# A change to a kernel

A Trainium2 kernel in raw Bass. Each change is traced through the code before it is run; then its result is given, and at the end why.

## The inputs

From the reference program:

~~~python
kernel_name = 'mk_adaln_d1_jaxref_r4_69b49a'
~~~

The reference program's inputs, by name, type and shape:

~~~text
L0_attn_out: float32 [4, 2048, 256]
L0_attn_Ww: float32 [256, 256]
L0_attn_Wr: float32 [256, 256]
L0_attn_decay: float32 [4]
L0_attn_log_alpha: float32 [4]
L0_ffn_w1_w: float32 [1024, 256]
L0_ffn_w1_s: float32 [1024]
L0_ffn_w2_w: float32 [1024, 256]
L0_ffn_w2_s: float32 [1024]
L0_ffn_h1_w: float32 [1024, 1024]
L0_ffn_h1_s: float32 [1024]
L0_ffn_h2_w: float32 [1024, 1024]
L0_ffn_h2_s: float32 [1024]
L0_ffn_w3_w: float32 [256, 1024]
L0_ffn_w3_s: float32 [256]
L0_c: float32 [4, 256]
L0_wmod: float32 [256, 1536]
~~~

## The kernel

This version passes the check below. Parts that the changes do not touch are left out, as marked.

~~~python
from contextlib import ExitStack
import numpy as np
import concourse.bass as bass
from concourse import mybir
F32 = mybir.dt.float32
F32R = mybir.dt.float32r
I32 = mybir.dt.int32
ACT = mybir.ActivationFunctionType
ALU = mybir.AluOpType
AX = mybir.AxisListType
P = 128
B, T, D = 4, 2048, 256
H, DH, C = 4, 64, 64
# ... lines 14 to 23 stand in the diff
EPS = 1e-5
# ... lines 25 to 31 left out
STAGES = 4
EARLY = 2 * STAGES
# ... lines 34 to 42 left out
def constants():
# ... lines 44 to 59 left out
        c[:, CO_BLK + k] = j[:, 0] // HB == k
# ... lines 61 to 67 stand in the diff
    pow_dram = nc.dram_tensor("decay_powers", (H, P), F32, kind="Internal").ap()
    with ExitStack() as ctx:
        def sb(name, shape, dt=F32, c=ctx):
            return c.enter_context(nc.sbuf_tensor(name, [P] + list(shape), dt))
        def sem(name):
            return ctx.enter_context(nc.semaphore(name))
        def sems(name, n):
            return [sem(f"{name}{i}") for i in range(n)]
        duo = [ctx.enter_context(nc.psum_tensor(f"duo{i}", [P, 2, 512], F32)) for i in range(2)]
        solo = [ctx.enter_context(nc.psum_tensor(f"solo{i}", [P, 512], F32)) for i in range(2)]
        mlp = [ctx.enter_context(nc.psum_tensor(f"mlp{i}", [P, 512], F32)) for i in range(2)]
        w_hi = sb("w_hi", [BLOCKS, P], F32R)
        wv_sb = sb("wv_sb", [KT, D])
# ... lines 81 to 87 stand in the diff
        level_mask = sb("level_mask", [LEVELS, 2, H // 2, C])
        intra_mask = sb("intra_mask", [2, NB, H // 2, C])
        head_decay = sb("head_decay", [H // 2, 2, C])
        tail_decay = sb("tail_decay", [H])
# ... lines 92 to 101 stand in the diff
        act_hi = [sb(f"act_hi{i}", [HK, TOK], F32R) for i in range(2)]
        act_lo = [sb(f"act_lo{i}", [HK, TOK], F32R) for i in range(2)]
        slot_diff = sb("slot_diff", [SLOTS])
        any_diff = sb("any_diff", [1])
# ... lines 106 to 112 stand in the diff
        silu_done, mod_full, mod_spread, col_full = sem("silu_done"), sem("mod_full"), sem("mod_spread"), sem("col_full")
        pool_done = sem("pool_done")
        def load_slot(sp, u):
            if u >= STAGES:
                sp.wait_ge(diff_done, u - STAGES + 1)
            sp.dma_start(wst[u % STAGES][:], wts[u]).then_inc(wst_in[u % STAGES], 16)
        def high_part(act, u):
            act.wait_ge(wst_in[u % STAGES], 16 * (u // STAGES + 1))
            act.copy(w_hi[:, SLOT * u:SLOT * (u + 1), :], wst[u % STAGES][:].rearrange("p (b n) -> p b n", n=P)).then_inc(hi_done, 1)
        def differs(dve, u):
            dve.wait_ge(hi_done, u + 1)
            if u > 0:
                dve.wait_ge(diff_done, u)
            dve.scalar_tensor_tensor(diff[:], wst[u % STAGES][:], 1.0,
                                     w_hi[:, SLOT * u:SLOT * (u + 1), :].bitcast(F32).rearrange("p b n -> p (b n)"),
                                     ALU.mult, ALU.not_equal, accum_out=slot_diff[:, u:u + 1]).then_inc(diff_done, 1)
        with ExitStack() as tmp:
            wmod_sb = sb("wmod_sb", [KT, 6 * D], F32, tmp)
# ... lines 131 to 137 stand in the diff
            NPAIR = H // 2
            dec = sb("dec", [NPAIR + H + NPAIR], F32, tmp)
            gam = sb("gam", [NPAIR + H + NPAIR], F32, tmp)
# ... lines 141 to 144 left out
            DEC_PAIR, DEC_ALL, DEC_ALPHA = slice(0, NPAIR), slice(NPAIR, NPAIR + H), slice(NPAIR + H, NPAIR + H + NPAIR)
            with nc.Block() as block:
                @block.sync
# ... lines 148 to 154 stand in the diff
                    sp.dma_start(wst[1][:], wts[1]).then_inc(wst_in[1], 16)
                    sp.wait_ge(pow_out, 16)
                    for c in range(2):
                        shifted = bass.AP(pow_dram.tensor, pow_dram.offset, [[1, C], [P, H], [1, C]])
                        sp.dma_start(hank[half(c)], shifted).then_inc(pow_in, 16)
# ... lines 160 to 164 left out
                def _(act):
# ... lines 166 to 170 left out
                    act.wait_ge(c_in, 2 * 16)
# ... lines 172 to 181 stand in the diff
                    pool.wait_ge(const_in, 16)
                    pool.tensor_scalar(edec[:, 0:NPAIR + H], dec[:, 0:NPAIR + H], -1.0, None, ALU.mult).then_inc(pool_done, 1)
                    pool.tensor_copy(edec[:, DEC_ALPHA], dec[:, DEC_ALPHA]).then_inc(pool_done, 1)
                    pool.memset(chunk_decay[:], float(C)).then_inc(pool_done, 1)
                    pool.wait_ge(pool_done, 3)
                    pool.tensor_tensor(gam[:], con[:, CO_E:CO_E + 1].to_broadcast([P, 2 * NPAIR + H]), edec[:], ALU.pow).then_inc(exp_ready, 1)
                    pool.wait_ge(gamma_ready, 1)
# ... lines 189 to 198 stand in the diff
                    dve.tensor_scalar(gam[:, 0:NPAIR + H], gam[:, 0:NPAIR + H], 1.0, None, ALU.add).then_inc(gamma_mid, 1)
# ... lines 200 to 202 left out
                    dve.tensor_copy(pow_row_sb[0:H, :], solo[1][0:H, 0:P]).then_inc(pow_row, 1)
# ... lines 204 to 240 left out
                    for u in range(2):
                        differs(dve, u)
                    modulation()
# ... lines 244 to 253 stand in the diff
                def _(pe):
                    pe.wait_ge(pow_ready, 1)
                    pe.transpose(solo[1][0:H, 0:P], powers[:], con[:, CO_ID:CO_ID + P]).then_inc(pow_turned, 1)
# ... lines 257 to 265 left out
                    mm.then_inc(col_full, 1)
                    pe.wait_ge(pow_in, 32)
                    flat = hank[:].rearrange("p h n -> p (h n)")
# ... lines 269 to 280 stand in the diff
def main(nc, ctx, sb, sem, sems, env):
    (x, wts, out, duo, solo, mlp, w_hi, wv_sb, wr_sb, con, scale_sb, ca1, sa, ga, gbs, cb1, sbm, level_mask, intra_mask,
     head_decay, tail_decay, chunk_decay, minus_half, flag_i, state, rT, xin, last, act_hi, act_lo, slot_diff, any_diff, row_diff) = (env[k] for k in (
# ... lines 284 to 286 left out
    x_in, const_in, diff_done, flag_col, flag_row, flag_max, flag_set, load_slot, high_part, differs = (env[k] for k in (
        "x_in", "const_in", "diff_done", "flag_col", "flag_row", "flag_max", "flag_set", "load_slot", "high_part", "differs"))
    ident = con[:, CO_ID:CO_ID + P]
    st1 = sb("st1", [NB, 6])
    mv1 = sb("mv1", [NB, 2])
    ve1 = sb("ve1", [NB])
    rstd1 = sb("rstd1", [NB])
# ... lines 294 to 298 left out
    gah = sb("gah", [NB, D])
    base = sb("base", [NB, D])
    hT = sb("hT", [KT, NB, P])
    v = sb("v", [NB, D])
# ... lines 303 to 309 stand in the diff
    inv_t = sb("inv_t", [2 * NP, HB])
    invT = sb("invT", [2, NP, C])
    mi = sb("mi", [2 * NP, HB])
    vn = sb("vn", [NP, 2, DH])
    o_state = sb("o_state", [NP, P])
    oT = sb("oT", [NP, P])
# ... lines 316 to 321 left out
    h2 = sb("h2", [KT, NB, P])
# ... lines 323 to 330 left out
    h_mid, h_ready, sq_ready, ss_ready = sem("h_mid"), sem("h_ready"), sem("sq_ready"), sem("ss_ready")
    ss_floor, rinv_ready, r_ready, gah_ready, base_ready = (sem(k) for k in (
        "ss_floor", "rinv_ready", "r_ready", "gah_ready", "base_ready"))
    hT_full, hT_ready, rT_full, rT_carry, rT_ready = (sem(k) for k in ("hT_full", "hT_ready", "rT_full", "rT_carry", "rT_ready"))
    v_full, v_ready, kg_ready = sem("v_full"), sem("v_ready"), sem("kg_ready")
    keys_in, last_in = sem("keys_in"), sem("last_in")
    gram_full, intra_ready, rg_ready = sem("gram_full"), sem("intra_ready"), sem("rg_ready")
    near_ready, gram_ready, silu_loaded = sems("near_ready", 2), sems("gram_ready", 2), sem("silu_loaded")
# ... lines 339 to 346 stand in the diff
    h2T_full, h2_ready, xh_ready, xl_ready = sem("h2T_full"), sem("h2_ready"), sem("xh_ready"), sem("xl_ready")
    l_full, l_act, l_ready = sems("l_full", 3), sems("l_act", 3), sems("l_ready", 3)
    prod_ready, l1_hi = sem("prod_ready"), sem("l1_hi")
    y_full, y_mid, y_ready = sems("y_full", NB), sems("y_mid", NB), sem("y_ready")
    y_out = sem("y_out")
    w_in = sem("w_in")
# ... lines 353 to 361 stand in the diff
        mixed += [next(next_layer) for _ in range(fill)] + [item]
    mixed += list(next_layer) + [("norm2", 0)]
    def put_after(item, *new):
        at = mixed.index(item) + 1
# ... lines 366 to 371 stand in the diff
    slot_at = {layers[(len(layers) - 4) * i // (SLOTS - EARLY)]: EARLY + i for i in range(SLOTS - EARLY)}
    def walk(part, now_on, pre=None, split=None):
        has_att, has_mlp, has_y, has_next = now_on
        for name, k in mixed:
            if name == "y":
                if has_y:
                    part(name, k)
            elif name in ("l1", "l2", "l3", "ln2"):
                if has_mlp:
                    part(name, k)
                elif has_att and split and (name, k) in slot_at:
                    split(slot_at[name, k])
            elif has_att:
                part(name, k)
            if has_next and pre and (name, k) in next_norm:
# ... lines 387 to 410 stand in the diff
        return HK * n - (HK - 1 - k)
    blocks = [(q, c, e) for q in range(NP) for c, e in ((0, 0), (1, 1), (0, 1), (1, 0))]
    quarters = [(e, q, c, i) for e in range(2) for q in range(NP) for c in range(2) for i in range(2)]
# ... lines 414 to 422 left out
    with nc.Block() as block:
        @block.sync
        def _(sp):
# ... lines 426 to 451 left out
                    load([(0, BLK_W3 + SLOT, SLOT)])
# ... lines 453 to 485 stand in the diff
            any_low = sp.value_load(flag_i[0:1, 0:1], min_val=0, max_val=1)
            with sp.If(any_low > 0):
# ... lines 488 to 494 stand in the diff
                pool.tensor_tensor(dst[:], src[:], minus_half[:, 0:src.shape[1]], ALU.pow).then_inc(done, 1)
            def pre(name, nxt):
                if name == "stats":
                    pool.wait_ge(ln1_ve, nxt)
                    rsqrt(rstd1, ve1, ln1_rstd)
# ... lines 500 to 520 stand in the diff
                        if level == 2:
                            pool.wait_ge(inv_sum, now)
                        if level >= 3:
                            pool.wait_ge(mi_full[level - 2], now)
                        for e in range(2):
                            if level == 1:
                                pool.wait_ge(gram_ready[e], now)
                            ins = pool.tensor_tensor(lv[level % 2][:, e].rearrange("p (b q) n -> p b (q n)", b=NB),
# ... lines 529 to 548 stand in the diff
                        act.wait_ge(hT_full, now)
                        act.copy(hT[:].rearrange("p k b n -> p (k b n)"), duo[0][:, 0, :]).then_inc(hT_ready, 1)
                    if name == "values":
                        act.wait_ge(v_full, now)
                        act.copy(v[:].rearrange("p b n -> p (b n)"), solo[0][:]).then_inc(v_ready, 1)
# ... lines 554 to 562 left out
                    if name == "upd" and k == LEVELS - 1:
# ... lines 564 to 567 left out
                        ins.then_inc(diag_ready, 1)
                        act.wait_ge(diag_ready, now)
                        act.wait_ge(upd_full[k], now)
                        for c in range(2):
                            ins = act.activation(invT[quarter(c, 0)].rearrange("p e q n -> p (e q) n")[:, :, HB:C],
# ... lines 573 to 590 stand in the diff
                        act.activation(unused[:], con[:, CO_E:CO_E + 1], ACT.Silu).then_inc(silu_loaded, 1)
# ... lines 592 to 614 left out
        def _(dve):
            def norm_stats(src, st, mv, ve, count, stats_done, mv_done, ve_done):
                for b in range(NB):
                    ins = dve.bn_stats(st[:, b, :], src[:, b, :])
                ins.then_inc(stats_done, 1)
                dve.wait_ge(const_in, 16)
                dve.wait_ge(stats_done, count)
                for b in range(NB):
                    ins = dve.bn_aggr(mv[:, b, :], st[:, b, :])
# ... lines 624 to 645 stand in the diff
                    dve.wait_ge(ss_ready, nxt)
                    dve.tensor_scalar(ssm[:], ss[:], 1e-24, None, ALU.max).then_inc(ss_floor, 1)
                if name == "unit":
# ... lines 649 to 655 stand in the diff
                                      ALU.subtract).then_inc(l_ready[layer], 1)
# ... lines 657 to 667 stand in the diff
                    if name == "gram":
# ... lines 669 to 685 left out
                    if name == "intra":
                        dve.wait_ge(gram_ready[1], now)
                        for e in range(2):
# ... lines 689 to 715 stand in the diff
                        dve.wait_ge(x1_ready, now)
# ... lines 717 to 741 left out
                    if name == "y":
# ... lines 743 to 757 stand in the diff
            dve.wait_ge(flag_row, 1)
            dve.tensor_reduce(row_diff[0:1, :], mlp[1][0:1, 0:P], AX.X, ALU.max).then_inc(flag_max, 1)
            dve.wait_ge(flag_max, 1)
            dve.tensor_scalar(flag_i[0:1, :], row_diff[0:1, :], 0.0, None, ALU.is_gt).then_inc(flag_set, 1)
            run(dve, step)
        @block.tensor
# ... lines 764 to 770 stand in the diff
                def product(dst, w, parts, is_first, is_last):
                    for i, part in enumerate(parts):
                        general_ops = (w[1], part.bitcast(F32)) if general else (w[0], part)
                        mm = pe.matmul(dst, *general_ops, start=is_first and i == 0, stop=is_last and i == 1)
# ... lines 775 to 807 left out
                def last_layer(k):
# ... lines 809 to 826 left out
                    mm.then_inc(y_full[k], 1)
                def part(name, k):
                    if name in ("l1", "l2", "l3"):
                        layer(name, k)
                    if name == "y":
# ... lines 832 to 837 stand in the diff
                        mm.then_inc(hT_full, 1)
# ... lines 839 to 841 left out
                        mm.then_inc(rT_full, 1)
                    if name == "values":
                        pe.wait_ge(hT_ready, now)
                        for b in range(NB):
                            for kt in range(KT):
                                mm = pe.matmul(solo[0][:, b * D:(b + 1) * D], hT[:, kt, b, :], wv_sb[:, kt, :], start=kt == 0, stop=kt == KT - 1)
                        mm.then_inc(v_full, 1)
                    if name == "gram":
# ... lines 850 to 857 stand in the diff
# ... lines 858 to 868 left out
                    if name == "upd":
# ... lines 870 to 874 left out
                        for e, q, c, i in quarters:
                            rows = quarter(c, i)
                            if k < LEVELS - 1 or i == 0:
                                mm = pe.matmul(of_head(duo[0][rows, 1, 0:2 * NP * HB])[:, e * NP + q, :], left[rows, e * NP + q, :],
                                               mi[rows, e * NP + q, :], start=True, stop=True)
# ... lines 880 to 919 stand in the diff
                            for hp in range(H // 2):
                                mm = pe.matmul(duo[1][:, 0, b * D:(b + 1) * D], oT[:, b * (H // 2) + hp, :], wr_sb[:, hp, :],
                                               start=hp == 0, stop=hp == H // 2 - 1)
                        mm.then_inc(ao_full, 1)
# ... lines 924 to 948 left out
    blocks = np.concatenate([turned(a["ffn_w1_w"]), turned(a["ffn_w2_w"]), turned(a["ffn_h1_w"]), turned(a["ffn_h2_w"]), w3], 1)
    rows = lambda w: w.reshape(KT, P, -1).transpose(1, 0, 2)
# ... lines 951 to 972 left out
~~~

## The check

Each version is built for the chip and then run in the instruction-level simulator with its race detector on. The run must end, and the outputs must be finite and agree with the reference within bounds. A version can fail by a data race, a semaphore race, a deadlock, NaN or inf, wrong values, a read of memory that it has not written, or a refusal by the build. The simulator fills memory that was never written with NaN and refuses most reads of bytes that still belong to an earlier tile. The race detector takes semaphore waits and drains, with what follows from them, as order. Queue order serves between TensorE's matmuls and transposes, except in the row-tile case below; on another engine it does not order a compute instruction's write after an earlier compute instruction's read, whatever the distance. It also counts as data races, when nothing orders them, two engines on one PSUM bank and 32-partition quadrant, reads included; two matmuls from different row tiles of one tiling mode into one bank and quadrant; and two Pool instructions in which different Q7 cores both read or both write the same 16 partitions, the cores being counted from each operand's start partition. A wait on an engine's compute instruction covers its earlier compute instructions. Most reads of SBUF or PSUM bytes last written under another tensor's name are refused, padding included.

## Change 1, to the kernel above

~~~diff
--- before.py
+++ after.py
@@ -14,10 +14,9 @@
 HID = 1024
 KT = D // P
 HK = HID // P
-NB = 2
-NG = B // NB
+NB = B // 2
 NP = NB * (H // 2)
-STEPS = (T // P) * NG
+STEPS = T // C
 TOK = NB * P
 LEVELS = 6
 HB = C // 2
@@ -61,7 +60,7 @@
     c[:, CO_E] = np.e
     return c
 def selectors():
-    return np.repeat(np.eye(B, dtype=np.float32), P, axis=1)
+    return np.repeat(np.eye(B, dtype=np.float32), C, axis=1)
 def half(k):
     return slice(C * k, C * k + C)
 def adaln_block(nc, x, wts, wv, wr, wmod, cT, scales, s3, decay, const, sel, out):
@@ -81,7 +80,7 @@
         wr_sb = sb("wr_sb", [KT, D])
         con = sb("con", [CO_N])
         scale_sb = sb("scale_sb", [4, HK])
-        mods = sb("mods", [B, 4, D])
+        mods = sb("mods", [NB, 4, D])
         sa, ca1, ga, gbs = (mods[:, :, k, :] for k in range(4))
         cb1 = sb("cb1", [KT, B])
         sbm = sb("sbm", [KT, B])
@@ -92,10 +91,10 @@
         chunk_decay = sb("chunk_decay", [H // 2])
         minus_half = sb("minus_half", [NB * H])
         flag_i = sb("flag_i", [1], I32)
-        state = [sb(f"state{g}", [NP, DH]) for g in range(NG)]
-        rT = [sb(f"rT{g}", [NP, P + 1]) for g in range(NG)]
+        state = sb("state", [NP, 2, DH])
+        rT = sb("rT", [NP, 2, C + 1])
         xin = sb("xin", [NB, D])
-        last = [sb(f"last{g}", [NB, D]) for g in range(NG)]
+        last = sb("last", [NB, D])
         with ExitStack() as early:
             wst = [sb(f"wst{s}", [SLOT * P], F32, early) for s in range(STAGES)]
             diff = sb("diff", [SLOT * P], F32, early)
@@ -106,7 +105,7 @@
         row_diff = sb("row_diff", [1])
         x_in = sem("x_in")
         decay_in, const_in, c_in, small_in, wst_in = sem("decay_in"), sem("const_in"), sem("c_in"), sem("small_in"), sems("wst_in", STAGES)
-        hi_done, diff_done, row_done, gate_done, spread = sem("hi_done"), sem("diff_done"), sem("row_done"), sem("gate_done"), sems("spread", 2)
+        hi_done, diff_done, row_done, gate_done = sem("hi_done"), sem("diff_done"), sem("row_done"), sem("gate_done")
         exp_ready, gamma_mid, gamma_ready, pow_ready = sem("exp_ready"), sem("gamma_mid"), sem("gamma_ready"), sem("pow_ready")
         pow_turned, pow_row, pow_out, pow_in, pow_full = sem("pow_turned"), sem("pow_row"), sem("pow_out"), sem("pow_in"), sem("pow_full")
         flag_col, flag_row, flag_max, flag_set = sem("flag_col"), sem("flag_row"), sem("flag_max"), sem("flag_set")
@@ -131,7 +130,7 @@
             cT_sb = sb("cT_sb", [KT, B], F32, tmp)
             scT = sb("scT", [KT, B], F32, tmp)
             s3_sb = sb("s3_sb", [D], F32, tmp)
-            sel_sb = sb("sel_sb", [B, P], F32, tmp)
+            sel_sb = sb("sel_sb", [NB, P], F32, tmp)
             row = sb("row", [4, D], F32, tmp)
             sgn = sb("sgn", [2, D], F32, tmp)
             mag = sb("mag", [2, D], F32, tmp)
@@ -148,7 +147,8 @@
                 def _(sp):
                     sp.dma_start(dec[:], decay).then_inc(decay_in, 16)
                     sp.dma_start(con[:], const).then_inc(const_in, 16)
-                    sp.dma_start(xin[:], x[0:NB, 0:P, :].rearrange("b p d -> p b d")).then_inc(x_in, 16)
+                    for c in range(2):
+                        sp.dma_start(xin[half(c)], x[c::2, 0:C, :].rearrange("b p d -> p b d")).then_inc(x_in, 16)
                     sp.dma_start(wst[0][:], wts[0]).then_inc(wst_in[0], 16)
                     sp.wait_ge(pow_row, 1)
                     sp.dma_start(pow_dram, pow_row_sb[0:H, :]).then_inc(pow_out, 16)
@@ -172,10 +172,12 @@
                     act.activation(scT[:], cT_sb[:], ACT.Silu).then_inc(silu_done, 1)
                     for u in range(EARLY // 2):
                         high_part(act, u)
-                    for b in range(B):
-                        act.wait_ge(mod_spread, b + 1)
-                        act.copy(mods[:, b, 0:2, :], duo[b % 2][:, 0, :].rearrange("p (k d) -> p k d", k=2)).then_inc(spread[0], 1)
-                        high_part(act, EARLY // 2 + b)
+                    for u in range(EARLY // 2, EARLY):
+                        if u - EARLY // 2 < NB:
+                            b = u - EARLY // 2
+                            act.wait_ge(mod_spread, b + 1)
+                            act.copy(mods[:, b, 0:2, :], duo[b][:, 0, :].rearrange("p (k d) -> p k d", k=2))
+                        high_part(act, u)
                 @block.gpsimd
                 def _(pool):
                     pool.wait_ge(decay_in, 16)
@@ -189,10 +191,9 @@
                     pool.tensor_tensor(powers[:], gam[:, DEC_ALL], con[:, CO_DIST:CO_DIST + 1].to_broadcast([P, H]), ALU.pow).then_inc(pow_ready, 1)
                     pool.tensor_tensor(chunk_decay[:], gam[:, DEC_PAIR], chunk_decay[:], ALU.pow)
                     pool.memset(minus_half[:], -0.5)
-                    for g in range(NG):
-                        pool.memset(state[g][:], 0.0)
-                        pool.memset(rT[g][:], 0.0)
-                        pool.memset(last[g][0:1], 0.0)
+                    pool.memset(state[:], 0.0)
+                    pool.memset(rT[:], 0.0)
+                    pool.memset(last[:], 0.0)
                 @block.vector
                 def _(dve):
                     dve.wait_ge(exp_ready, 1)
@@ -244,10 +245,12 @@
                     for u in range(2, EARLY // 2):
                         differs(dve, u)
                     tables()
-                    for b in range(B):
-                        dve.wait_ge(mod_spread, b + 1)
-                        dve.tensor_copy(mods[:, b, 2:4, :], duo[b % 2][:, 1, :].rearrange("p (k d) -> p k d", k=2)).then_inc(spread[1], 1)
-                        differs(dve, EARLY // 2 + b)
+                    for u in range(EARLY // 2, EARLY):
+                        if u - EARLY // 2 < NB:
+                            b = u - EARLY // 2
+                            dve.wait_ge(mod_spread, b + 1)
+                            dve.tensor_copy(mods[:, b, 2:4, :], duo[b][:, 1, :].rearrange("p (k d) -> p k d", k=2))
+                        differs(dve, u)
                     for h in range(NPAIR):
                         dve.tensor_scalar(wr_sb[:, h, :], wr_sb[:, h, :], gam[:, NPAIR + H + h:NPAIR + H + h + 1], None, ALU.mult)
                 @block.tensor
@@ -269,12 +272,9 @@
                     pe.matmul(solo[0][:, 0:H * C], con[:, CO_TURN:CO_TURN + P], flat, start=True, stop=True).then_inc(pow_full, 1)
                     pe.matmul(solo[1][:, 0:H * C], con[:, CO_ROW:CO_ROW + P], flat, start=True, stop=True).then_inc(pow_full, 1)
                     pe.wait_ge(gate_done, 4)
-                    for b in range(B):
-                        if b >= 2:
-                            for i in range(2):
-                                pe.wait_ge(spread[i], b - 1)
+                    for b in range(NB):
                         for i in range(2):
-                            mm = pe.matmul(duo[b % 2][:, i, :], sel_sb[0:B, b, :], row[0:B, 2 * i:2 * i + 2, :].rearrange("p k d -> p (k d)"),
+                            mm = pe.matmul(duo[b][:, i, :], sel_sb[0:B, b, :], row[0:B, 2 * i:2 * i + 2, :].rearrange("p k d -> p (k d)"),
                                            start=True, stop=True)
                         mm.then_inc(mod_spread, 1)
         main(nc, ctx, sb, sem, sems, locals())
@@ -303,7 +303,7 @@
     kg = sb("kg", [NP, 2, DH])
     gram = sb("gram", [2, NP, C])
     intra = sb("intra", [2, NP, C])
-    rg = sb("rg", [NP, P])
+    rg = sb("rg", [NP, 2, C])
     lv = [sb(f"lv{i}", [2, NP, C]) for i in range(2)]
     near = lv[0][:].rearrange("p e q n -> p (e q) n")
     inv = sb("inv", [2 * NP, HB])
@@ -339,8 +339,9 @@
     inv_sum, inv_ready, inv_t_ready, invT_ready = sem("inv_sum"), sems("inv_ready", LEVELS), sems("inv_t_ready", LEVELS), sem("invT_ready")
     diag_ready = sem("diag_ready")
     lv_ready, mi_full, mi_ready, upd_full = (sems(k, LEVELS) for k in ("lv_ready", "mi_full", "mi_ready", "upd_full"))
-    pred_full, u_ready, vn_full, vn_ready, ds_full, state_ready = (sems(k, 2) for k in (
-        "pred_full", "u_ready", "vn_full", "vn_ready", "ds_full", "state_ready"))
+    pred_full, inter_full, u_ready, vn_full, vn_ready, ds_full, state_ready = (sem(k) for k in (
+        "pred_full", "inter_full", "u_ready", "vn_full", "vn_ready", "ds_full", "state_ready"))
+    state_decayed = sem("state_decayed")
     o_state_ready, oT_ready, ao_full, ao_scaled, x1_ready = sem("o_state_ready"), sem("oT_ready"), sem("ao_full"), sem("ao_scaled"), sem("x1_ready")
     ln2_stats, ln2_mv, ln2_ve, ln2_rstd, xn2_ready = (sem(k) for k in (
         "ln2_stats", "ln2_mv", "ln2_ve", "ln2_rstd", "xn2_ready"))
@@ -353,9 +354,9 @@
     y_half = sems("y_half", NB)
     layers = [(name, m) for name in ("l1", "l2", "l3") for m in range(HK)]
     chain = [(name, k) for k in range(1, LEVELS) for name in ("mi", "upd")]
-    chain += [(name, c) for c in range(2) for name in ("pred", "new", "state")] + [("attn_out", 0)]
-    mixed = [("start", 0), ("y", 0), ("ln2", 0), ("y", 1), ("gram", 0), ("values", 0), ("keys", 0)]
-    FILL = {("mi", 1): 2, ("upd", 1): 2, ("mi", 2): 2, ("upd", 2): 2, ("pred", 0): 0}
+    chain += [(name, 0) for name in ("pred", "new", "state", "attn_out")]
+    mixed = [("start", 0), ("y", 0), ("ln2", 0), ("y", 1), ("gram", 0), ("values", 0)]
+    FILL = {item: 2 for item in chain[:8]}
     next_layer = iter(layers)
     for k, item in enumerate(chain):
         fill = FILL.get(item, 1)
@@ -366,6 +367,7 @@
         mixed[at:at] = new
     put_after(("l1", 1), ("turn", 0))
     put_after(("upd", 2), ("intra", 0))
+    put_after(("upd", 4), ("keys", 0))
     for k in range(1, LEVELS - 1):
         put_after(("upd", k), ("turn", k))
     next_norm = {("turn", 2): "stats", ("turn", 3): "norm", ("mi", 4): "length", ("upd", 5): "unit"}
@@ -387,24 +389,22 @@
                 pre(next_norm[name, k])
     ALL = (True, True, True, True)
     def first_step(step):
-        step(0, 0, 0, (True, False, False, True))
+        step(0, 0, (True, False, False, True))
     def run(eng, step):
-        step(1, 1, 0, (True, True, False, True))
-        step(2, 0, 1, ALL)
+        step(1, 1, (True, True, False, True))
+        step(2, 0, ALL)
         with eng.Fori(2, STEPS // 2) as i:
-            step(2 * i - 1, 1, i - 1, ALL)
-            step(2 * i, 0, i, ALL)
-        step(STEPS - 1, 1, STEPS // 2 - 1, (True, True, True, False))
-        step(STEPS, 0, STEPS // 2, (False, True, True, False))
-        step(STEPS + 1, 1, STEPS // 2, (False, False, True, False))
+            step(2 * i - 1, 1, ALL)
+            step(2 * i, 0, ALL)
+        step(STEPS - 1, 1, (True, True, True, False))
+        step(STEPS, 0, (False, True, True, False))
+        step(STEPS + 1, 1, (False, False, True, False))
     def after(eng, semaphore, value):
         if not isinstance(value, int) or value > 0:
             eng.wait_ge(semaphore, value)
-    def tokens(dram, g, t):
-        rows = slice(t * P, (t + 1) * P) if isinstance(t, int) else bass.ds(t * P, P)
-        return dram[g * NB:(g + 1) * NB, rows, :].rearrange("b p d -> p b d")
-    def pairs(ap):
-        return ap.rearrange("p (q n) -> p q n", q=NP)
+    def tokens(dram, c, t):
+        rows = slice(t * C, (t + 1) * C) if isinstance(t, int) else bass.ds(t * C, C)
+        return dram[c::2, rows, :].rearrange("b p d -> p b d")
     def grams(e):
         return duo[1][:, e, 0:NP * (C + 1)].rearrange("p (q n) -> p q n", n=C + 1)
     def nth(n, k):
@@ -453,33 +453,39 @@
             def program(general):
                 run(sp, lambda *args: step(general, *args))
             kg_rows = kg[:].rearrange("p (b q) e d -> p b (q e d)", b=NB)
-            def keys(g):
-                sp.dma_start(kg_rows[1:P], r[0:P - 1]).then_inc(keys_in, 16)
-                sp.dma_start(kg_rows[0:1], last[g][0:1]).then_inc(keys_in, 16)
-            def last_token(n, g):
-                sp.wait_ge(kg_ready, n + 1)
-                sp.dma_start(last[g][0:1], r[P - 1:P]).then_inc(last_in, 16)
-            def step(general, n, g, t, now_on):
+            def keys():
+                for c in range(2):
+                    sp.dma_start(kg_rows[C * c + 1:C * c + C], r[C * c:C * c + C - 1]).then_inc(keys_in, 16)
+                    sp.dma_start(kg_rows[C * c:C * c + 1], last[C * c:C * c + 1]).then_inc(keys_in, 16)
+            def last_token(n):
+                sp.wait_ge(keys_in, 64 * (n + 1))
+                for c in range(2):
+                    sp.dma_start(last[C * c:C * c + 1], r[C * c + C - 1:C * c + C]).then_inc(last_in, 16)
+            def load_tokens(t):
+                for c in range(2):
+                    sp.dma_start(xin[half(c)], tokens(x, c, t)).then_inc(x_in, 16)
+            def step(general, n, g, now_on):
                 has_att, has_mlp, has_y, has_next = now_on
                 if has_att:
                     sp.wait_ge(base_ready, n + 1)
-                    keys(g)
+                    keys()
                 if has_next:
-                    sp.dma_start(xin[:], tokens(x, 1 - g, t + g)).then_inc(x_in, 16)
+                    load_tokens(n + 1)
+                if has_att:
+                    last_token(n)
                 if has_y:
                     if general:
                         load_last(n - 1)
                     sp.wait_ge(y_ready, n - 1)
-                    sp.dma_start(tokens(out, g, t - 1), y[:]).then_inc(y_out, 16)
-                if has_att:
-                    last_token(n, g)
+                    for c in range(2):
+                        sp.dma_start(tokens(out, c, n - 2), y[half(c)]).then_inc(y_out, 16)
                 if has_mlp and general:
                     load_layers(n)
             sp.wait_ge(r_ready, 1)
-            keys(0)
+            keys()
             sp.wait_ge(base_ready, 1)
-            sp.dma_start(xin[:], tokens(x, 1, 0)).then_inc(x_in, 16)
-            last_token(0, 0)
+            load_tokens(1)
+            last_token(0)
             for u in range(EARLY + STAGES, SLOTS):
                 load_slot(sp, u)
             sp.wait_ge(flag_set, 1)
@@ -488,7 +494,7 @@
                 program(True)
             with sp.Else():
                 program(False)
-            sp.wait_ge(y_out, 16 * STEPS)
+            sp.wait_ge(y_out, 32 * STEPS)
         @block.gpsimd
         def _(pool):
             def rsqrt(dst, src, done):
@@ -500,21 +506,21 @@
                 if name == "length":
                     pool.wait_ge(ss_floor, nxt)
                     rsqrt(rinv, ssm, rinv_ready)
-            def residual(g, nxt, now):
+            def residual(nxt, now):
                 pool.wait_ge(h_ready, nxt)
-                pool.tensor_tensor(gah[:], h[:], ga[:, g * NB:(g + 1) * NB, :], ALU.mult).then_inc(gah_ready, 1)
+                pool.tensor_tensor(gah[:], h[:], ga, ALU.mult).then_inc(gah_ready, 1)
                 pool.wait_ge(gah_ready, nxt)
                 if now is not None:
                     pool.wait_ge(x1_ready, now)
                 pool.tensor_tensor(base[:], xin[:], gah[:], ALU.add).then_inc(base_ready, 1)
-            def step(n, g, t, now_on):
+            def step(n, g, now_on):
                 now, has_next = n + 1, now_on[3]
                 def part(name, k):
                     if name == "start":
                         pool.wait_ge(rT_ready, now)
-                        pool.tensor_tensor(rg[:].rearrange("p (b q) n -> p b q n", b=NB),
-                                           rT[g][:, :, 1:P + 1].rearrange("p (b q) n -> p b q n", b=NB),
-                                           head_decay[:].rearrange("p q c n -> p q (c n)").unsqueeze(1).to_broadcast([P, NB, H // 2, P]),
+                        pool.tensor_tensor(rg[:].rearrange("p (b q) c n -> p b (q c) n", b=NB),
+                                           rT[:].rearrange("p (b q) c n -> p b (q c) n", b=NB)[:, :, :, 1:C + 1],
+                                           head_decay[:].rearrange("p q c n -> p (q c) n").unsqueeze(1).to_broadcast([P, NB, H, C]),
                                            ALU.mult).then_inc(rg_ready, 1)
                     if name == "gram" or (name == "mi" and k < LEVELS - 1):
                         level = k + 1
@@ -529,20 +535,25 @@
                                                      gram[:, e].rearrange("p (b q) n -> p b (q n)", b=NB),
                                                      level_mask[:, level, e].rearrange("p q n -> p (q n)").unsqueeze(1).to_broadcast([P, NB, P]), ALU.mult)
                         ins.then_inc(lv_ready[level], 1)
+                    if name == "pred":
+                        pool.wait_ge(inter_full, now)
+                        by_head = state[:].rearrange("p (b q) c d -> p b q (c d)", b=NB)
+                        pool.tensor_tensor(by_head, by_head, chunk_decay[:].unsqueeze(1).unsqueeze(3).to_broadcast([P, NB, H // 2, 2 * DH]),
+                                           ALU.mult).then_inc(state_decayed, 1)
                     if name == "attn_out":
                         pool.wait_ge(ln2_ve, now)
                         rsqrt(rstd2, ve2, ln2_rstd)
                         if has_next:
-                            residual(1 - g, n + 2, now)
+                            residual(n + 2, now)
                 walk(part, now_on, lambda name: pre(name, n + 2))
             pre("stats", 1)
             pre("length", 1)
-            residual(0, 1, None)
+            residual(1, None)
             first_step(step)
             run(pool, step)
         @block.scalar
         def _(act):
-            def step(n, g, t, now_on):
+            def step(n, g, now_on):
                 now = n + 1
                 def part(name, k):
                     if name == "start":
@@ -573,18 +584,18 @@
                                                  of_head(duo[0][quarter(c, 0), 1, 0:2 * NP * HB]), ACT.Copy, scale=-1.0)
                         ins.then_inc(invT_ready, 1)
                     if name == "new":
-                        act.wait_ge(vn_full[k], now)
-                        act.copy(vn[half(k)].rearrange("p q e n -> p (q e n)"), solo[1][half(k), :]).then_inc(vn_ready[k], 1)
-                    if name == "state" and k == 1:
-                        act.wait_ge(ds_full[1], now)
-                        act.copy(o_state[:].rearrange("p q n -> p (q n)"), duo[0][:, 1, :]).then_inc(o_state_ready, 1)
+                        act.wait_ge(vn_full, now)
+                        act.copy(vn[:].rearrange("p q e n -> p (q e n)"), solo[1][:]).then_inc(vn_ready, 1)
+                    if name == "state":
+                        act.wait_ge(inter_full, now)
+                        act.copy(o_state[:].rearrange("p q n -> p (q n)"), solo[0][:]).then_inc(o_state_ready, 1)
                     if name == "ln2":
                         act.wait_ge(h2T_full, n)
                         for kt in range(KT):
-                            for b in range(NB):
-                                ins = act.activation(h2[:, kt, b, :], solo[1][:, (kt * NB + b) * P:(kt * NB + b + 1) * P], ACT.Identity,
-                                                     bias=sbm[:, kt, (1 - g) * NB + b:(1 - g) * NB + b + 1],
-                                                     scale=cb1[:, kt, (1 - g) * NB + b:(1 - g) * NB + b + 1])
+                            for b in range(B):
+                                cols = slice(kt * TOK + b * C, kt * TOK + b * C + C)
+                                ins = act.activation(h2[:].rearrange("p k b n -> p (k b n)")[:, cols], solo[1][:, cols], ACT.Identity,
+                                                     bias=sbm[:, kt, b:b + 1], scale=cb1[:, kt, b:b + 1])
                         ins.then_inc(h2_ready, 1)
                     if name == "norm2":
                         after(act, silu_loaded, n)
@@ -624,22 +635,22 @@
                 ins.then_inc(mv_done, 1)
                 dve.wait_ge(mv_done, count)
                 dve.tensor_scalar(ve[:], mv[:, :, 1], EPS, None, ALU.add).then_inc(ve_done, 1)
-            def pre(name, g, nxt):
+            def pre(name, nxt):
                 if name == "stats":
-                    dve.wait_ge(x_in, 16 * nxt)
+                    dve.wait_ge(x_in, 32 * nxt)
                     norm_stats(xin, st1, mv1, ve1, nxt, ln1_stats, ln1_mv, ln1_ve)
                 if name == "norm":
                     dve.wait_ge(ln1_rstd, nxt)
                     after(dve, base_ready, nxt - 1)
                     for b in range(NB):
-                        ins = dve.scalar_tensor_tensor(h[:, b, :], xin[:, b, :], mv1[:, b, 0:1], ca1[:, g * NB + b, :], ALU.subtract, ALU.mult)
+                        ins = dve.scalar_tensor_tensor(h[:, b, :], xin[:, b, :], mv1[:, b, 0:1], ca1[:, b, :], ALU.subtract, ALU.mult)
                     ins.then_inc(h_mid, 1)
                     dve.wait_ge(h_mid, nxt)
                     for b in range(NB):
-                        ins = dve.scalar_tensor_tensor(h[:, b, :], h[:, b, :], rstd1[:, b:b + 1], sa[:, g * NB + b, :], ALU.mult, ALU.add)
+                        ins = dve.scalar_tensor_tensor(h[:, b, :], h[:, b, :], rstd1[:, b:b + 1], sa[:, b, :], ALU.mult, ALU.add)
                     ins.then_inc(h_ready, 1)
                     dve.wait_ge(h_ready, nxt)
-                    after(dve, last_in, 16 * (nxt - 1))
+                    after(dve, last_in, 32 * (nxt - 1))
                     dve.tensor_tensor(r[:], h[:], h[:], ALU.mult).then_inc(sq_ready, 1)
                     dve.wait_ge(sq_ready, nxt)
                     dve.tensor_reduce(ss[:], r[:].rearrange("p b (h d) -> p (b h) d", h=H), AX.X, ALU.add).then_inc(ss_ready, 1)
@@ -649,7 +660,7 @@
                     dve.wait_ge(rinv_ready, nxt)
                     dve.tensor_tensor(r[:].rearrange("p b (h d) -> p (b h) d", h=H), h[:].rearrange("p b (h d) -> p (b h) d", h=H),
                                       rinv[:].unsqueeze(2).to_broadcast([P, NB * H, DH]), ALU.mult).then_inc(r_ready, 1)
-            def step(n, g, t, now_on):
+            def step(n, g, now_on):
                 now = n + 1
                 def low_part(layer, k):
                     dve.tensor_tensor(act_lo[layer % 2][:, k, :], full[k % 2][:], act_hi[layer % 2][:, k, :].bitcast(F32),
@@ -657,11 +668,12 @@
                 def part(name, k):
                     if name == "start":
                         dve.wait_ge(rT_full, now)
-                        dve.tensor_copy(rT[g][:, :, 0:1], rT[g][:, :, P:P + 1]).then_inc(rT_carry, 1)
+                        rT_cols = rT[:].rearrange("p q c n -> p (q c) n")
+                        dve.tensor_copy(rT_cols[:, :, 0:1], rT_cols[:, :, C:C + 1]).then_inc(rT_carry, 1)
                         dve.wait_ge(rT_carry, now)
-                        dve.tensor_copy(rT[g][:, :, 1:P + 1], pairs(duo[0][:, 1, :])).then_inc(rT_ready, 1)
+                        dve.tensor_copy(rT_cols[:, :, 1:C + 1], duo[0][:, 1, :].rearrange("p (q n) -> p q n", n=C)).then_inc(rT_ready, 1)
                     if name == "keys":
-                        dve.wait_ge(keys_in, 32 * now)
+                        dve.wait_ge(keys_in, 64 * now)
                         by_head = kg[:].rearrange("p (b q) e d -> p b (q e) d", b=NB)
                         dve.tensor_tensor(by_head, by_head,
                                           tail_decay[:].unsqueeze(1).unsqueeze(3).to_broadcast([P, NB, H, DH]), ALU.mult).then_inc(kg_ready, 1)
@@ -689,27 +701,24 @@
                             ins = dve.tensor_tensor(intra[:, e], grams(e)[:, :, 1:C + 1], intra_mask[:, e].rearrange("p b q n -> p (b q) n"), ALU.mult)
                         ins.then_inc(intra_ready, 1)
                     if name == "pred":
-                        if k == 0:
-                            dve.wait_ge(v_ready, now)
-                        dve.wait_ge(pred_full[k], now)
-                        by_head = v[half(k)].rearrange("p b (q e d) -> p e (b q) d", e=2, d=DH)
-                        dve.tensor_tensor(by_head, by_head, duo[1][half(k), :, 0:NP * DH].rearrange("p e (q d) -> p e q d", q=NP), ALU.subtract).then_inc(u_ready[k], 1)
+                        dve.wait_ge(v_ready, now)
+                        dve.wait_ge(pred_full, now)
+                        by_head = v[:].rearrange("p b (q e d) -> p e (b q) d", e=2, d=DH)
+                        dve.tensor_tensor(by_head, by_head, duo[1][:, :, 0:NP * DH].rearrange("p e (q d) -> p e q d", q=NP), ALU.subtract).then_inc(u_ready, 1)
                     if name == "state":
-                        dve.wait_ge(ds_full[k], now)
-                        s = state[g][:].rearrange("p (b q) d -> p q b d", b=NB)
-                        ds = solo[0][:, 0:NP * DH].rearrange("p (b q d) -> p q b d", b=NB, d=DH)
-                        for q in range(H // 2):
-                            ins = dve.scalar_tensor_tensor(s[:, q], s[:, q], chunk_decay[:, q:q + 1], ds[:, q], ALU.mult, ALU.add)
-                        ins.then_inc(state_ready[k], 1)
-                        if k == 1:
-                            dve.wait_ge(o_state_ready, now)
-                            dve.tensor_tensor(oT[:].rearrange("p q n -> p (q n)"), o_state[:].rearrange("p q n -> p (q n)"),
-                                              duo[0][:, 0, :], ALU.add).then_inc(oT_ready, 1)
+                        by_chunk = "p q (c n) -> p c q n"
+                        dve.wait_ge(ds_full, now)
+                        dve.wait_ge(o_state_ready, now)
+                        dve.tensor_tensor(oT[:].rearrange(by_chunk, c=2), o_state[:].rearrange(by_chunk, c=2),
+                                          duo[0][:, :, 0:NP * C].rearrange("p c (q n) -> p c q n", n=C), ALU.add).then_inc(oT_ready, 1)
+                        dve.wait_ge(state_decayed, now)
+                        s = state[:].rearrange("p q c d -> p c q d")
+                        dve.tensor_tensor(s, s, duo[0][:, :, NP * C:NP * C + NP * DH].rearrange("p c (q d) -> p c q d", d=DH), ALU.add).then_inc(state_ready, 1)
                     if name == "attn_out":
                         xo = x1[g]
                         dve.wait_ge(ao_full, now)
                         dve.tensor_tensor(xo[:], duo[1][:, 0, :].rearrange("p (b n) -> p b n", b=NB),
-                                          ga[:, g * NB:(g + 1) * NB, :], ALU.mult).then_inc(ao_scaled, 1)
+                                          ga, ALU.mult).then_inc(ao_scaled, 1)
                         dve.wait_ge(ao_scaled, now)
                         dve.wait_ge(base_ready, now)
                         dve.tensor_tensor(xo[:], xo[:], base[:], ALU.add).then_inc(x1_ready, 1)
@@ -743,15 +752,15 @@
                         m = n - 1
                         dve.wait_ge(y_full[k], m)
                         if k == 0:
-                            after(dve, y_out, 16 * (m - 1))
-                        dve.tensor_tensor(y[:, k, :], mlp[k][:, 0:D], gbs[:, g * NB + k, :], ALU.mult).then_inc(y_mid[k], 1)
+                            after(dve, y_out, 32 * (m - 1))
+                        dve.tensor_tensor(y[:, k, :], mlp[k][:, 0:D], gbs[:, k, :], ALU.mult).then_inc(y_mid[k], 1)
                         dve.wait_ge(y_mid[k], m)
                         ins = dve.tensor_tensor(y[:, k, :], y[:, k, :], x1[g][:, k, :], ALU.add)
                         if k == NB - 1:
                             ins.then_inc(y_ready, 1)
-                walk(part, now_on, lambda name: pre(name, 1 - g, n + 2), lambda slot: differs(dve, slot))
+                walk(part, now_on, lambda name: pre(name, n + 2), lambda slot: differs(dve, slot))
             for name in ("stats", "norm", "unit"):
-                pre(name, 0, 1)
+                pre(name, 1)
             first_step(step)
             dve.wait_ge(diff_done, SLOTS)
             dve.tensor_reduce(any_diff[:], slot_diff[:], AX.X, ALU.max).then_inc(flag_col, 1)
@@ -764,7 +773,7 @@
         def _(pe):
             def program(general):
                 run(pe, lambda *args: step(general, *args))
-            def step(general, n, g, t, now_on):
+            def step(general, n, g, now_on):
                 now = n + 1
                 def weights_in(m, u):
                     pe.wait_ge(w_in, 32 * units_done(m, u))
@@ -832,6 +841,7 @@
                         last_layer(k)
                     if name == "start":
                         pe.wait_ge(h_ready, now)
+                        after(pe, state_ready, now - 1)
                         for kt in range(KT):
                             for b in range(NB):
                                 mm = pe.transpose(duo[0][:, 0, (kt * NB + b) * P:(kt * NB + b + 1) * P], h[:, b, kt * P:(kt + 1) * P], ident)
@@ -850,8 +860,7 @@
                         pe.wait_ge(const_in, 16)
                         pe.wait_ge(rT_ready, now)
                         for q, c, e in blocks:
-                            keys = rT[g][half(e), q, C * c:C * c + C]
-                            mm = pe.matmul(grams(e)[half(c), q, :], keys, rT[g][half(e), q, C * c:C * c + C + 1], start=True, stop=True)
+                            mm = pe.matmul(grams(e)[half(c), q, :], rT[half(e), q, c, 0:C], rT[half(e), q, c, :], start=True, stop=True)
                         mm.then_inc(gram_full, 1)
                     if name == "mi":
                         pe.wait_ge(const_in, 16)
@@ -880,40 +889,38 @@
                         mm.then_inc(upd_full[k], 1)
                     if name == "pred":
                         pe.wait_ge(const_in, 16)
-                        if k == 0:
-                            pe.wait_ge(intra_ready, now)
-                        else:
-                            pe.wait_ge(state_ready[0], now)
-                        for q in range(NP):
-                            for e in range(2):
-                                mm = pe.matmul(duo[1][half(k), e, q * DH:(q + 1) * DH], rT[g][half(e), q, C * k:C * k + C],
-                                               state[g][half(e), q, :], start=True, stop=True)
-                        mm.then_inc(pred_full[k], 1)
+                        pe.wait_ge(intra_ready, now)
+                        for q, c, e in blocks:
+                            mm = pe.matmul(duo[1][half(c), e, q * DH:(q + 1) * DH], rT[half(e), q, c, 0:C],
+                                           state[half(e), q, c, :], start=True, stop=True)
+                        mm.then_inc(pred_full, 1)
+                        pe.wait_ge(const_in, 16)
+                        pe.wait_ge(rg_ready, now)
+                        for q, c, e in blocks:
+                            mm = pe.matmul(solo[0][half(e), (2 * q + c) * C:(2 * q + c + 1) * C], state[half(e), q, c, :],
+                                           rg[half(e), q, c, :], start=True, stop=True)
+                        mm.then_inc(inter_full, 1)
                     if name == "new":
                         pe.wait_ge(const_in, 16)
-                        if k == 0:
-                            pe.wait_ge(invT_ready, now)
-                        pe.wait_ge(u_ready[k], now)
+                        pe.wait_ge(invT_ready, now)
+                        pe.wait_ge(u_ready, now)
                         for q, (b, hp) in enumerate(pair_of):
                             for e in range(2):
                                 hd = hp * 2 + e
-                                mm = pe.matmul(solo[1][half(k), q * P + DH * e:q * P + DH * e + DH], invT[half(k), e, q, :],
-                                               v[half(k), b, hd * DH:(hd + 1) * DH], start=True, stop=True)
-                        mm.then_inc(vn_full[k], 1)
+                                for c in range(2):
+                                    mm = pe.matmul(solo[1][half(c), q * P + DH * e:q * P + DH * e + DH], invT[half(c), e, q, :],
+                                                   v[half(c), b, hd * DH:(hd + 1) * DH], start=True, stop=True)
+                        mm.then_inc(vn_full, 1)
                     if name == "state":
                         pe.wait_ge(const_in, 16)
-                        if k == 0:
-                            pe.wait_ge(rg_ready, now)
-                        if k == 0:
-                            pe.wait_ge(kg_ready, now)
-                        pe.wait_ge(vn_ready[k], now)
-                        for q in range(NP):
-                            for e in range(2):
-                                cols = slice(q * P + C * k, q * P + C * k + C)
-                                pe.matmul(duo[0][half(e), 1, cols], state[g][half(e), q, :], rg[half(e), q, C * k:C * k + C], start=True, stop=True)
-                                pe.matmul(duo[0][half(e), 0, cols], vn[half(k), q, e, :], intra[half(k), e, q, :], start=True, stop=True)
-                                mm = pe.matmul(solo[0][half(e), q * DH:(q + 1) * DH], kg[half(k), q, e, :], vn[half(k), q, e, :], start=True, stop=True)
-                        mm.then_inc(ds_full[k], 1)
+                        pe.wait_ge(kg_ready, now)
+                        pe.wait_ge(vn_ready, now)
+                        for q, c, e in blocks:
+                            pe.matmul(duo[0][half(e), c, q * C:(q + 1) * C], vn[half(c), q, e, :], intra[half(c), e, q, :], start=True, stop=True)
+                        for q, c, e in blocks:
+                            mm = pe.matmul(duo[0][half(e), c, NP * C + q * DH:NP * C + (q + 1) * DH], kg[half(c), q, e, :],
+                                           vn[half(c), q, e, :], start=True, stop=True)
+                        mm.then_inc(ds_full, 1)
                     if name == "attn_out":
                         pe.wait_ge(oT_ready, now)
                         for b in range(NB):
~~~

### Trace

**Step 1. The diff, in order.**
- NB = 2, NG removed, STEPS = T // C = 32. Selectors repeat each batch 64 times instead of 128.
- `mods` [NB, 4, D]; single `state` [NP, 2, DH], `rT` [NP, 2, C+1], `last`; `spread` removed; `sel_sb` [NB, P].
- Preamble: xin arrives as two half loads; the act and dve spreads are cut to two, from `duo[b]`; three memsets; PE selector matmuls cut to two.
- `rg` [NP, 2, C]; single semaphores for pred, u, vn, ds and state; new `inter_full` and `state_decayed`.
- `mixed`: one recurrence pass, and "keys" moves behind ("upd", 4).
- sp: keys in four DMAs, `last_token` waits on `keys_in`, halves of x and y.
- pool: rg and a new state decay. act: vn, o_state, h2. dve: rT carry, keys, pred, state, y. PE: start wait, gram, pred plus inter, new, state.

**Step 2. Is the batch layout consistent?** Half c of the partitions holds `dram[c::2]`, so index b there is batch 2b+c. `sel_sb[0:B, b, :]` takes columns 128b to 128b+127: batch 2b for 64 columns, then 2b+1. That matches. In "ln2" the columns `kt*TOK + b*C` for b = 0..3 lie at nb = b//2, c = b%2, which is batch b, and `cb1[:, kt, b]` agrees. `ga`, `gbs` and `ca1` are [P, NB, D] per partition. The sel DMA line is left out.

**Step 3. Preamble.** EARLY = 8. For u = 4, 5 the copies read `duo[0]` and `duo[1]`, act from bank 0 and dve from bank 1; PE never rewrites them, so dropping the `spread` waits exposes nothing. The copies carry no increment, but the printed readers of `mods` lie in the later Block. The memsets cover all of `state`, `rT` and `last`, including `last[64]`, which is newly read.

**Step 4. Step counts.** Step 0, then 1 and 2, loop i = 2..15 giving 3..30, then 31, 32, 33. Step n loads tokens n+1: step 30 loads block 31, step 31 loads none. y runs in steps 2..33 and writes block n-2, so 0..31. The final `y_out` is 32*32 = 1024. `x_in` gives 32 per block, waited as 32*nxt. For m = 1 the y wait is skipped; for m = 2 it is 32.

**Step 5. keys, last and r.** Step n adds 64 to `keys_in`. `last_token(n)` waits 64*(n+1), then writes `last[0]` and `last[64]`; this follows the reads of `last` by keys(n). Does keys(n+1) see the new `last`? It waits `base_ready` n+2; pool waited `x1_ready` n+1; dve had passed `after(dve, last_in, 32 * (nxt - 1))` with nxt = n+2, value 32(n+1), at ("turn", 3), ahead of x1. The same wait protects r against both the keys reads and the last reads. keys(n+1) overwrites `kg` only after x1_ready(n+1), hence after PE's state matmuls.

**Step 6. Can the moved keys deadlock?** `put_after` yields upd 4, turn 4, keys. The "norm" at turn 3 now comes before dve's keys. It waits for `last_in`, which needs `keys_in` but no longer `kg_ready`, so dve does not wait on its own later work. PE waits `kg_ready` at "state", behind keys in the walk. FILL takes 16 layers for eight items and six more for the others, 22 of 24; `next` never runs dry.

**Step 7. rT and gram.** The transposed r has columns q*128 + c*64 + n, matching "p (q c) n". Column 0 takes the old column 64 of the same batch parity, and a wait on `rT_carry` stands before the overwrite. Gram outputs go to bank e from row tile e. Pool's rg shapes are [P, 2, 4, 64] on all three operands; the (q c) merge has strides 130 and 65, mergeable.

**Step 8. pred and inter.** pred: rows half(e), bank e of duo[1], so row tiles never share a bank. inter: rows half(e) into `solo[0][half(e)]`, one bank but disjoint quadrants; columns (2q+c)*64 end at 512. `rg_ready` is waited. Old state: PE passed `after(pe, state_ready, now - 1)`.

**Step 9. Does inter overwrite `solo[0]` while act still copies v?** Previously the first write there came behind `u_ready`, itself behind `v_ready`. Now PE has waited `intra_ready` and `rg_ready`, neither visibly covering the v copy. From step 1 on, the MLP handshakes with act probably cover it; in step 0 the mi/upd/turn waits can. PE's upd reads `mi` and `left`, whose producers are in left-out lines; act has left-out lines after "values" in that range. The chain takes ten further products, each handed through another engine. If act makes any of these copies, its completion covers the v copy. The printed lines show no failure, and this remains the thinnest place.

**Step 10. Decay and state update.** Pool waits `inter_full`, which is behind both pred and inter since matmuls complete in program order. The operands are [P, 2, 2, 128] with `chunk_decay` broadcast. dve waits `ds_full`, `o_state_ready`, `state_decayed`, then adds with one PSUM input. gamma^64*S + ds is the old formula. Act's next o_state write waits inter_full(n+1), behind state_ready(n), behind the oT read.

**Step 11. new and state on PE.** new: row tile c to `solo[1][half(c)]`, disjoint quadrants; `invT_ready` is from act, after its ln2 read of solo[1]. state: row tile c to `duo[0]` bank c, columns 0..255 for output and 256..511 for ds, exactly one bank. Bank 1's last upd read by act is behind `invT_ready`, and bank 0's hT copy behind `hT_ready`. The next start rewrites both banks only after `state_ready`. `oT` regroups [P, 2, 4, 64] on each side, and o_state column q*128 + c*64 + n matches (2q+c)*64.

**Step 12. Remaining reuse.** v: act's next copy waits `v_full`, later on PE than new. duo[1]: attn_out writes bank 0 after `oT_ready`, which is after dve's pred read. solo[0]: the next "values" waits `hT_ready`, after act's o_state copy. vn is rewritten after `vn_full`, later than the previous state matmuls. xin is reloaded only after `base_ready`. SBUF use falls: `mods` and `last` halve, and rT shrinks from 2*516 to 520 floats.

**Step 13. Removed names.** `NG`, `pairs`, `spread` and `t` have no printed use left. Left-out lines cannot be judged.

**Step 14. Weighing.** Values, counts and orders agree on all printed lines. The riskiest new access is inter's write to `solo[0]`, expected to be closed by act-made copies that PE awaits in the inverse chain; the moved `last_token` is closed by `sp.wait_ge(keys_in, 64 * (n + 1))`. A pass is forecast; the alternative would be a data race at solo[0] in step 0.

Verdict before the run: it passes the check (chance of passing: 82 in 100).

### Result

The version passed the check. It also gave the right result on a Trainium2 chip.

## Why change 1 passed

A near version failed with a data race:

~~~text
PsumBankConflict: PSUM bank conflict (core 0): PE WRITE(duo0) and the earlier DVE READ(duo0) both use PSUM bank 0, partitions 0-31, and nothing orders them: the earlier instruction is DVE instruction #183 and engine PE is only synchronized with DVE instructions through #182.
Prior Instruction I-2377 : DVE TensorTensor wait:S[state_decayed]>=2 out=[dt.float32@state_set:[[512, 128], [64, 2], [128, 4], [1, 64]]] in=[dt.float32@state_set:[[512, 128], [64, 2], [128, 4], [1, 64]], dt.float32@duo0_set+256:[[1024, 128], [512, 2], [1, 256]]] op=AluOpType.add  update:S[state_ready]++1
[cut]
~~~

From that version to this one:

~~~diff
--- before.py
+++ after.py
@@ -842,4 +842,5 @@
                     if name == "start":
                         pe.wait_ge(h_ready, now)
+                        after(pe, state_ready, now - 1)
                         for kt in range(KT):
                             for b in range(NB):
@@ -890,5 +891,4 @@
                         pe.wait_ge(const_in, 16)
                         pe.wait_ge(intra_ready, now)
-                        after(pe, state_ready, now - 1)
                         for q, c, e in blocks:
                             mm = pe.matmul(duo[1][half(c), e, q * DH:(q + 1) * DH], rT[half(e), q, c, 0:C],
~~~

The change puts the state increment into `duo[0]`, columns 256 to 511 of both banks, so DVE's state add reads the banks that the next "start" overwrites. `h_ready` does not cover that read: the next `h` is made at ("turn", 3), before "state". `oT_ready`, which PE awaits in "attn_out", covers the oT add but not the state add after it. The line that closes it is `after(pe, state_ready, now - 1)` in "start", before the transposes into bank 0; the bank 1 rewrite follows on the same queue.

The near version had that wait only in "pred", after those writes. Its message names the DVE add with `wait:S[state_decayed]>=2`, so n = 1, reading `duo0_set+256`, as DVE instruction #183, with PE synchronized through #182. #182 is likely the oT add, and the PE write likely a "start" transpose of n = 2; the message does not print its id. The deciding rule is the checker's, and the PSUM page agrees: two engines may not access one bank and 32-partition quadrant at once, even at different columns. In "start" the wait also still precedes the reads of `state` in "pred".

The trace in hindsight. The forecast was right. Step 11 decided the case: "The next start rewrites both banks only after `state_ready`". Step 14 ranked another place as riskiest.

Step 13 is false in "`NG`, `pairs`, `spread` and `t` have no printed use left": `t` is still used in `load_tokens(t)` and `tokens(dram, c, t)`; what went is the `t` parameter of `step`. Step 1 is also false in "PE selector matmuls cut to two": the loop over `b` is cut to two rounds of two matmuls each, so four remain of eight.

Step 9 rested on left-out lines and a guess ("probably cover it"), and step 14 expected act-made copies in the inverse chain to close `solo[0]`. The pass shows that the checker finds the v copy ordered before the inter products, without showing which line does it. The omitted `sel` load and the left-out lines of step 13 also caused no failure.

To carry over. When a change moves a result into a PSUM bank that the next step's first matmuls or transposes rewrite, check that PE waits for the last read of that bank before those writes; a wait for an earlier read, or one placed later for another buffer, does not cover it.
